# Embedding gather ordering on the Pool queue, and the Sync-queue waits that pace the scratch reloads

A Trainium2 kernel in raw Bass, reviewed for correctness before it was run.

## The reference

~~~python
import numpy as np
import jax
import jax.numpy as jnp
def _softmax(x, axis=-1):
    return jax.nn.softmax(x, axis=axis)
def _gelu(x):
    return jax.nn.gelu(x, approximate=True)
def _silu(x):
    return jax.nn.silu(x)
def _sigmoid(x):
    return jax.nn.sigmoid(x)
def _layernorm(x, axis=-1, eps=1e-05):
    m = jnp.mean(x, axis=axis, keepdims=True)
    v = jnp.var(x, axis=axis, keepdims=True)
    return (x - m) / jnp.sqrt(v + eps)
def _scatter_add(tgt, idx, src, axis=0):
    return tgt.at[idx].add(src)
def _segment_sum(src, seg, n):
    return jax.ops.segment_sum(src, seg, n)
kernel_name = 'mk_dlrm_tower_d1_rec_r8_067574'
def setup_inputs(seed: int=0):
    np.random.seed(seed)
    _w = jnp.asarray
    def _rec_inputs():
        import jax
        import jax.numpy as jnp
        _tk = jax.random.key(seed)
        dense_ctx = jax.random.normal(jax.random.fold_in(_tk, 190), (512, 16), jnp.float32)
        ids = jnp.stack([jax.random.randint(jax.random.fold_in(_tk, 200 + f), (512,), 0, v, jnp.int32) for f, v in enumerate([12500, 1000, 125000, 12500, 1250, 1250, 1250, 12500, 12500, 125000, 125000, 1250, 125000, 125000, 125000, 1000, 1000, 1250, 1000, 1250, 1250, 1250, 12500, 12500, 1000, 1000, 12500, 125000, 12500, 12500, 125000, 1000, 125000, 1250, 12500, 12500, 125000, 125000, 1250])], axis=1)
        tbl_0 = 0.05 * jax.random.normal(jax.random.fold_in(_tk, 500 + 0), (12500, 16), jnp.float32)
        tbl_1 = 0.05 * jax.random.normal(jax.random.fold_in(_tk, 500 + 1), (1000, 16), jnp.float32)
        tbl_2 = 0.05 * jax.random.normal(jax.random.fold_in(_tk, 500 + 2), (125000, 16), jnp.float32)
        tbl_3 = 0.05 * jax.random.normal(jax.random.fold_in(_tk, 500 + 3), (12500, 16), jnp.float32)
        tbl_4 = 0.05 * jax.random.normal(jax.random.fold_in(_tk, 500 + 4), (1250, 16), jnp.float32)
        tbl_5 = 0.05 * jax.random.normal(jax.random.fold_in(_tk, 500 + 5), (1250, 16), jnp.float32)
        tbl_6 = 0.05 * jax.random.normal(jax.random.fold_in(_tk, 500 + 6), (1250, 16), jnp.float32)
        tbl_7 = 0.05 * jax.random.normal(jax.random.fold_in(_tk, 500 + 7), (12500, 16), jnp.float32)
        tbl_8 = 0.05 * jax.random.normal(jax.random.fold_in(_tk, 500 + 8), (12500, 16), jnp.float32)
        tbl_9 = 0.05 * jax.random.normal(jax.random.fold_in(_tk, 500 + 9), (125000, 16), jnp.float32)
        tbl_10 = 0.05 * jax.random.normal(jax.random.fold_in(_tk, 500 + 10), (125000, 16), jnp.float32)
        tbl_11 = 0.05 * jax.random.normal(jax.random.fold_in(_tk, 500 + 11), (1250, 16), jnp.float32)
        tbl_12 = 0.05 * jax.random.normal(jax.random.fold_in(_tk, 500 + 12), (125000, 16), jnp.float32)
        tbl_13 = 0.05 * jax.random.normal(jax.random.fold_in(_tk, 500 + 13), (125000, 16), jnp.float32)
        tbl_14 = 0.05 * jax.random.normal(jax.random.fold_in(_tk, 500 + 14), (125000, 16), jnp.float32)
        tbl_15 = 0.05 * jax.random.normal(jax.random.fold_in(_tk, 500 + 15), (1000, 16), jnp.float32)
        tbl_16 = 0.05 * jax.random.normal(jax.random.fold_in(_tk, 500 + 16), (1000, 16), jnp.float32)
        tbl_17 = 0.05 * jax.random.normal(jax.random.fold_in(_tk, 500 + 17), (1250, 16), jnp.float32)
        tbl_18 = 0.05 * jax.random.normal(jax.random.fold_in(_tk, 500 + 18), (1000, 16), jnp.float32)
        tbl_19 = 0.05 * jax.random.normal(jax.random.fold_in(_tk, 500 + 19), (1250, 16), jnp.float32)
        tbl_20 = 0.05 * jax.random.normal(jax.random.fold_in(_tk, 500 + 20), (1250, 16), jnp.float32)
        tbl_21 = 0.05 * jax.random.normal(jax.random.fold_in(_tk, 500 + 21), (1250, 16), jnp.float32)
        tbl_22 = 0.05 * jax.random.normal(jax.random.fold_in(_tk, 500 + 22), (12500, 16), jnp.float32)
        tbl_23 = 0.05 * jax.random.normal(jax.random.fold_in(_tk, 500 + 23), (12500, 16), jnp.float32)
        tbl_24 = 0.05 * jax.random.normal(jax.random.fold_in(_tk, 500 + 24), (1000, 16), jnp.float32)
        tbl_25 = 0.05 * jax.random.normal(jax.random.fold_in(_tk, 500 + 25), (1000, 16), jnp.float32)
        tbl_26 = 0.05 * jax.random.normal(jax.random.fold_in(_tk, 500 + 26), (12500, 16), jnp.float32)
        tbl_27 = 0.05 * jax.random.normal(jax.random.fold_in(_tk, 500 + 27), (125000, 16), jnp.float32)
        tbl_28 = 0.05 * jax.random.normal(jax.random.fold_in(_tk, 500 + 28), (12500, 16), jnp.float32)
        tbl_29 = 0.05 * jax.random.normal(jax.random.fold_in(_tk, 500 + 29), (12500, 16), jnp.float32)
        tbl_30 = 0.05 * jax.random.normal(jax.random.fold_in(_tk, 500 + 30), (125000, 16), jnp.float32)
        tbl_31 = 0.05 * jax.random.normal(jax.random.fold_in(_tk, 500 + 31), (1000, 16), jnp.float32)
        tbl_32 = 0.05 * jax.random.normal(jax.random.fold_in(_tk, 500 + 32), (125000, 16), jnp.float32)
        tbl_33 = 0.05 * jax.random.normal(jax.random.fold_in(_tk, 500 + 33), (1250, 16), jnp.float32)
        tbl_34 = 0.05 * jax.random.normal(jax.random.fold_in(_tk, 500 + 34), (12500, 16), jnp.float32)
        tbl_35 = 0.05 * jax.random.normal(jax.random.fold_in(_tk, 500 + 35), (12500, 16), jnp.float32)
        tbl_36 = 0.05 * jax.random.normal(jax.random.fold_in(_tk, 500 + 36), (125000, 16), jnp.float32)
        tbl_37 = 0.05 * jax.random.normal(jax.random.fold_in(_tk, 500 + 37), (125000, 16), jnp.float32)
        tbl_38 = 0.05 * jax.random.normal(jax.random.fold_in(_tk, 500 + 38), (1250, 16), jnp.float32)
        _rk = jax.random.fold_in(_tk, 7)
        W_top1 = 0.0606339 * jax.random.normal(jax.random.fold_in(_tk, 801), (272, 512), jnp.float32)
        W_top2 = 0.0441942 * jax.random.normal(jax.random.fold_in(_tk, 802), (512, 256), jnp.float32)
        W_top3 = 0.0625 * jax.random.normal(jax.random.fold_in(_tk, 803), (256, 1), jnp.float32)
        b_top1 = jnp.zeros((512,), jnp.float32)
        b_top2 = jnp.zeros((256,), jnp.float32)
        return (dense_ctx, ids, tbl_0, tbl_1, tbl_2, tbl_3, tbl_4, tbl_5, tbl_6, tbl_7, tbl_8, tbl_9, tbl_10, tbl_11, tbl_12, tbl_13, tbl_14, tbl_15, tbl_16, tbl_17, tbl_18, tbl_19, tbl_20, tbl_21, tbl_22, tbl_23, tbl_24, tbl_25, tbl_26, tbl_27, tbl_28, tbl_29, tbl_30, tbl_31, tbl_32, tbl_33, tbl_34, tbl_35, tbl_36, tbl_37, tbl_38, W_top1, b_top1, W_top2, b_top2, W_top3)
    dense_ctx, ids, tbl_0, tbl_1, tbl_2, tbl_3, tbl_4, tbl_5, tbl_6, tbl_7, tbl_8, tbl_9, tbl_10, tbl_11, tbl_12, tbl_13, tbl_14, tbl_15, tbl_16, tbl_17, tbl_18, tbl_19, tbl_20, tbl_21, tbl_22, tbl_23, tbl_24, tbl_25, tbl_26, tbl_27, tbl_28, tbl_29, tbl_30, tbl_31, tbl_32, tbl_33, tbl_34, tbl_35, tbl_36, tbl_37, tbl_38, W_top1, b_top1, W_top2, b_top2, W_top3 = _rec_inputs()
    def _L0_rec_setup():
        import jax, jax.numpy as jnp
        import numpy as np
        LAYER_SIZES = [128, 128, 128]
        F0 = 39
        D = 16
        B = 256
        key = jax.random.key(seed)
        ks = jax.random.split(key, 4)
        field_nums = [F0, LAYER_SIZES[0] // 2, LAYER_SIZES[1] // 2]
        x = jax.random.normal(ks[0], (B, F0, D), dtype=jnp.float32)
        W0 = jax.random.normal(ks[1], (F0 * field_nums[0], LAYER_SIZES[0]), dtype=jnp.float32) * 0.05
        W1 = jax.random.normal(ks[2], (F0 * field_nums[1], LAYER_SIZES[1]), dtype=jnp.float32) * 0.05
        W2 = jax.random.normal(ks[3], (F0 * field_nums[2], LAYER_SIZES[2]), dtype=jnp.float32) * 0.05
        b0 = jnp.zeros((LAYER_SIZES[0],), jnp.float32)
        b1 = jnp.zeros((LAYER_SIZES[1],), jnp.float32)
        b2 = jnp.zeros((LAYER_SIZES[2],), jnp.float32)
        return {'x': x, 'W0': W0, 'W1': W1, 'W2': W2, 'b0': b0, 'b1': b1, 'b2': b2}
    _L0_rec_all = _L0_rec_setup()
    _L0_rec_in = {k: v for k, v in _L0_rec_all.items() if k in ('W0', 'W1', 'W2', 'b0', 'b1', 'b2')}
    del _L0_rec_all
    return {'dense_ctx': dense_ctx, 'ids': ids, 'tbl_0': tbl_0, 'tbl_1': tbl_1, 'tbl_2': tbl_2, 'tbl_3': tbl_3, 'tbl_4': tbl_4, 'tbl_5': tbl_5, 'tbl_6': tbl_6, 'tbl_7': tbl_7, 'tbl_8': tbl_8, 'tbl_9': tbl_9, 'tbl_10': tbl_10, 'tbl_11': tbl_11, 'tbl_12': tbl_12, 'tbl_13': tbl_13, 'tbl_14': tbl_14, 'tbl_15': tbl_15, 'tbl_16': tbl_16, 'tbl_17': tbl_17, 'tbl_18': tbl_18, 'tbl_19': tbl_19, 'tbl_20': tbl_20, 'tbl_21': tbl_21, 'tbl_22': tbl_22, 'tbl_23': tbl_23, 'tbl_24': tbl_24, 'tbl_25': tbl_25, 'tbl_26': tbl_26, 'tbl_27': tbl_27, 'tbl_28': tbl_28, 'tbl_29': tbl_29, 'tbl_30': tbl_30, 'tbl_31': tbl_31, 'tbl_32': tbl_32, 'tbl_33': tbl_33, 'tbl_34': tbl_34, 'tbl_35': tbl_35, 'tbl_36': tbl_36, 'tbl_37': tbl_37, 'tbl_38': tbl_38, 'W_top1': W_top1, 'b_top1': b_top1, 'W_top2': W_top2, 'b_top2': b_top2, 'W_top3': W_top3, 'L0_rec_W0': _L0_rec_in['W0'], 'L0_rec_W1': _L0_rec_in['W1'], 'L0_rec_W2': _L0_rec_in['W2'], 'L0_rec_b0': _L0_rec_in['b0'], 'L0_rec_b1': _L0_rec_in['b1'], 'L0_rec_b2': _L0_rec_in['b2']}
def reference(dense_ctx, ids, tbl_0, tbl_1, tbl_2, tbl_3, tbl_4, tbl_5, tbl_6, tbl_7, tbl_8, tbl_9, tbl_10, tbl_11, tbl_12, tbl_13, tbl_14, tbl_15, tbl_16, tbl_17, tbl_18, tbl_19, tbl_20, tbl_21, tbl_22, tbl_23, tbl_24, tbl_25, tbl_26, tbl_27, tbl_28, tbl_29, tbl_30, tbl_31, tbl_32, tbl_33, tbl_34, tbl_35, tbl_36, tbl_37, tbl_38, W_top1, b_top1, W_top2, b_top2, W_top3, L0_rec_W0, L0_rec_W1, L0_rec_W2, L0_rec_b0, L0_rec_b1, L0_rec_b2):
    import jax
    import jax.numpy as jnp
    def _L0_rec_ref(x, W0, W1, W2, b0, b1, b2):
        import jax, jax.numpy as jnp
        import numpy as np
        LAYER_SIZES = [128, 128, 128]
        F0 = 39
        D = 16
        B = 256
        Ws = [W0, W1, W2]
        bs = [b0, b1, b2]
        h = x
        outs = []
        n_layers = len(LAYER_SIZES)
        for i, S in enumerate(LAYER_SIZES):
            Fk = h.shape[1]
            Wr = Ws[i].reshape(F0, Fk, S)
            out = jax.nn.relu(jnp.einsum('bfd,bgd,fgs->bsd', x, h, Wr) + bs[i][None, :, None])
            if i != n_layers - 1:
                h, direct = (out[:, :S // 2], out[:, S // 2:])
            else:
                direct = out
            outs.append(direct)
        result = jnp.concatenate(outs, axis=1)
        return jnp.sum(result, axis=-1)
    e = jnp.stack([tbl_0[ids[:, 0]], tbl_1[ids[:, 1]], tbl_2[ids[:, 2]], tbl_3[ids[:, 3]], tbl_4[ids[:, 4]], tbl_5[ids[:, 5]], tbl_6[ids[:, 6]], tbl_7[ids[:, 7]], tbl_8[ids[:, 8]], tbl_9[ids[:, 9]], tbl_10[ids[:, 10]], tbl_11[ids[:, 11]], tbl_12[ids[:, 12]], tbl_13[ids[:, 13]], tbl_14[ids[:, 14]], tbl_15[ids[:, 15]], tbl_16[ids[:, 16]], tbl_17[ids[:, 17]], tbl_18[ids[:, 18]], tbl_19[ids[:, 19]], tbl_20[ids[:, 20]], tbl_21[ids[:, 21]], tbl_22[ids[:, 22]], tbl_23[ids[:, 23]], tbl_24[ids[:, 24]], tbl_25[ids[:, 25]], tbl_26[ids[:, 26]], tbl_27[ids[:, 27]], tbl_28[ids[:, 28]], tbl_29[ids[:, 29]], tbl_30[ids[:, 30]], tbl_31[ids[:, 31]], tbl_32[ids[:, 32]], tbl_33[ids[:, 33]], tbl_34[ids[:, 34]], tbl_35[ids[:, 35]], tbl_36[ids[:, 36]], tbl_37[ids[:, 37]], tbl_38[ids[:, 38]]], axis=1)
    z = _L0_rec_ref(e, L0_rec_W0, L0_rec_W1, L0_rec_W2, L0_rec_b0, L0_rec_b1, L0_rec_b2)
    z = z.reshape(z.shape[0], -1)
    h = jnp.concatenate([z, dense_ctx], axis=1)
    h = jnp.maximum(h @ W_top1 + b_top1, 0.0)
    h = jnp.maximum(h @ W_top2 + b_top2, 0.0)
    y = h @ W_top3
    return y
_drawn_inputs = setup_inputs
def setup_inputs(seed=0):
    import zlib
    import numpy as np
    out = dict(_drawn_inputs(seed))
    spreads = {'b_top1': (0.0, 0.8),
     'b_top2': (0.0, 0.8),
     'L0_rec_b0': (0.0, 0.335),
     'L0_rec_b1': (0.0, 0.483),
     'L0_rec_b2': (0.0, 0.282)}
    factors = {'tbl_0': 8.0,
     'tbl_1': 8.0,
     'tbl_2': 8.0,
     'tbl_3': 8.0,
     'tbl_4': 8.0,
     'tbl_5': 8.0,
     'tbl_6': 8.0,
     'tbl_7': 8.0,
     'tbl_8': 8.0,
     'tbl_9': 8.0,
     'tbl_10': 8.0,
     'tbl_11': 8.0,
     'tbl_12': 8.0,
     'tbl_13': 8.0,
     'tbl_14': 8.0,
     'tbl_15': 8.0,
     'tbl_16': 8.0,
     'tbl_17': 8.0,
     'tbl_18': 8.0,
     'tbl_19': 8.0,
     'tbl_20': 8.0,
     'tbl_21': 8.0,
     'tbl_22': 7.436,
     'tbl_23': 8.0,
     'tbl_24': 8.0,
     'tbl_25': 8.0,
     'tbl_26': 8.0,
     'tbl_27': 8.0,
     'tbl_28': 8.0,
     'tbl_29': 8.0,
     'tbl_30': 8.0,
     'tbl_31': 7.584,
     'tbl_32': 8.0,
     'tbl_33': 8.0,
     'tbl_34': 8.0,
     'tbl_35': 8.0,
     'tbl_36': 8.0,
     'tbl_37': 8.0,
     'tbl_38': 8.0,
     'L0_rec_W0': 6.551,
     'L0_rec_W1': 3.28,
     'dense_ctx': 6.376}
    for name, (base, spread) in spreads.items():
        noise = np.random.default_rng([zlib.crc32(name.encode()), seed]).standard_normal(out[name].shape)
        drawn = base * np.exp(spread * noise) if base else spread * noise
        out[name] = jnp.asarray(drawn.astype(out[name].dtype))
    for name, factor in factors.items():
        out[name] = (out[name] * factor).astype(out[name].dtype)
    return out
~~~

## The kernel before

This version failed with a data race:

~~~text
RaceCondition: Serialization hazard (Pool instruction with Q7 core 0 writing SBUF partitions 64-79 then Pool instruction with Q7 core 4 writing SBUF partitions 64-79): the earlier instruction is Pool instruction #6 and engine Pool is only synchronized with Pool instructions through #4 when the current instruction issues; two Q7 cores both reading, or both writing, the same 16 SBUF partitions at the same time can corrupt data and hang the Pool engine (seen on trn2 hardware). Make the Pool engine wait for the earlier instruction's completion before it issues the current one.
Earlier instruction:
I-256 :  PL Memset out=[dt.float32@w2_raw_set+166272:[[2560, 64], [1, 128]]] mode=Const constant=0  update:S[w_padded]++1
Current instruction:
I-258 :  PL TensorTensor wait:S[ids_loaded]>=32 out=[dt.int32@rows_now_set:[[10, 128], [1, 10]]] in=[dt.int32@ids_sb_set:[[160, 128], [1, 10]], dt.int32@bases_sb_set:[[10, 128], [1, 10]]] op=AluOpType.add  update:S[rows_ready]++1
~~~

~~~python
from contextlib import ExitStack
import concourse.bass as bass
from concourse import mybir
ALU = mybir.AluOpType
ACT = mybir.ActivationFunctionType
AX = mybir.AxisListType
F32 = mybir.dt.float32
F32R = mybir.dt.float32r
I32 = mybir.dt.int32
FIELDS = 39
DIM = 16
BATCH = 512
SIZE = 128
HALF = SIZE // 2
VOCAB = [12500, 1000, 125000, 12500, 1250, 1250, 1250, 12500, 12500, 125000, 125000, 1250, 125000,
         125000, 125000, 1000, 1000, 1250, 1000, 1250, 1250, 1250, 12500, 12500, 1000, 1000, 12500,
         125000, 12500, 12500, 125000, 1000, 125000, 1250, 12500, 12500, 125000, 125000, 1250]
COLS = 512
ROWS = COLS // DIM
CHUNKS = BATCH // ROWS
PER = 128 // ROWS
GATHERS = -(-FIELDS // PER)
LAST = (FIELDS - PER * (GATHERS - 1)) * ROWS
SHIFTS = 3
PAIR_ROWS = FIELDS * SHIFTS
TILES0 = 7
MIRRORED = range(1, 19)
ARRANGED = FIELDS + SHIFTS * TILES0 - 1
TILES = -(-FIELDS // 2)
PIECE = 4
PIECES = TILES // PIECE
RING = 3
MODES1 = "VFVFVFVFVF"
MODES0 = "VFVF"
MODES2 = "FVFVFVFVFV"
GROUPS1 = [(1, j, 2, m) for j, m in zip(range(0, TILES, 2), MODES1)]
GROUPS0 = [(0, j, min(2, TILES0 - j), m) for j, m in zip(range(0, TILES0, 2), MODES0)]
GROUPS2 = [(2, j, 2, m) for j, m in zip(range(0, TILES, 2), MODES2)]
GROUPS = GROUPS1 + GROUPS0 + GROUPS2
N1, N0 = len(GROUPS1), len(GROUPS0)
END1, END0 = N1 - 1, N1 + N0 - 1
LAYER0 = range(N1, N1 + N0)
GROUP_ROWS = {0: PAIR_ROWS, 1: 128, 2: 128}
PROLOGUE, FINAL = 0, CHUNKS
def earlier(g, run=None):
    if run == PROLOGUE:
        return GROUPS[N1:g]
    if run == FINAL and g > END0:
        return GROUPS0 + GROUPS[:N1] + GROUPS[END0 + 1:g]
    return GROUPS0 + GROUPS[:g]
def slot(g, run=None):
    return len(earlier(g, run)) % RING
def split_in(modes, groups=GROUPS):
    return sum(m in modes for *_, m in groups)
assert len(GROUPS) % RING == 0
def build(nc, table, ids, bases, dense, w0, w0_mirror, w1, w2, b0, b1, b2, wt1, bt1, wt2, bt2, wt3, out):
    ctx = ExitStack()
    def sb(name, shape, dt=F32):
        return ctx.enter_context(nc.sbuf_tensor(name, shape, dt))
    def ps(name):
        return ctx.enter_context(nc.psum_tensor(name, [128, COLS], F32))
    def sem(name):
        return ctx.enter_context(nc.semaphore(name))
    with ctx:
        x_scratch = nc.dram_tensor("x_scratch", [CHUNKS, ARRANGED + 1, COLS], F32, kind="Internal")
        ids_sb = sb("ids_sb", [128, CHUNKS * GATHERS], I32)
        bases_sb = sb("bases_sb", [128, GATHERS], I32)
        rows_now = sb("rows_now", [128, GATHERS], I32)
        gathered_x = sb("gathered_x", [128, GATHERS, DIM])
        w_raw = {0: sb("w0_raw", [PAIR_ROWS, TILES0, SIZE]), 1: sb("w1_raw", [128, TILES, SIZE]),
                 2: sb("w2_raw", [128, TILES, SIZE])}
        mirror = sb("mirror", [PAIR_ROWS, TILES0, SIZE])
        split_tiles, split_list = {}, []
        for layer, j, n, m in GROUPS0 + GROUPS1 + GROUPS2:
            if m != "F":
                split_list.append((layer, j, n, len(split_tiles)))
                for t in range(j, j + n):
                    split_tiles[layer, t] = len(split_tiles)
        w_hi = sb("w_hi", [128, len(split_tiles), SIZE], F32R)
        w_lo = sb("w_lo", [128, len(split_tiles), SIZE], F32R)
        bias = {0: sb("bias0", [128, 1]), 1: sb("bias1", [128, 1]), 2: sb("bias2", [128, 1])}
        x_pairs = sb("x_pairs", [128, TILES, COLS])
        x_same = sb("x_same", [PAIR_ROWS, COLS])
        x_shifted = sb("x_shifted", [PAIR_ROWS, TILES0, COLS])
        h1 = sb("h1", [128, COLS])
        h2 = sb("h2", [128, COLS])
        direct01 = sb("direct01", [128, COLS])
        direct2 = sb("direct2", [128, COLS])
        z = sb("z", [128, RING, 2, COLS])
        z_hi = sb("z_hi", [128, RING, 2, COLS], F32R)
        z_lo = sb("z_lo", [128, RING, 2, COLS], F32R)
        pooled01 = sb("pooled01", [128, BATCH])
        pooled2 = sb("pooled2", [128, BATCH])
        dense_sb = sb("dense_sb", [DIM, BATCH])
        wt1_sb = sb("wt1_sb", [128, 2, 512])
        wt1_dense = sb("wt1_dense", [DIM, 512])
        wt2_sb = sb("wt2_sb", [128, 4, 256])
        wt3_sb = sb("wt3_sb", [128, 2])
        bt1_sb = sb("bt1_sb", [128, 4])
        bt2_sb = sb("bt2_sb", [128, 2])
        top1 = x_pairs[:, 0:4, :]
        top2 = x_pairs[:, 4:6, :]
        y_sb = sb("y_sb", [128, BATCH // 128])
        acc = {0: ps("acc0"), 1: ps("acc1"), 2: ps("acc2")}
        top_acc = [ps("top_acc0"), ps("top_acc1")]
        y_acc = ps("y_acc")
        ids_loaded = sem("ids_loaded")
        rows_ready = sem("rows_ready")
        x_gathered = sem("x_gathered")
        scratch_written = sem("scratch_written")
        x_same_loaded = sem("x_same_loaded")
        x_shifted_loaded = sem("x_shifted_loaded")
        x_pairs_loaded = [sem(f"x_pairs_loaded{p}") for p in range(PIECES)]
        w_loaded = {n: sem(f"w{n}_loaded") for n in (0, 1, 2)}
        mirror_loaded = sem("mirror_loaded")
        top_loaded = sem("top_loaded")
        w0_summed = sem("w0_summed")
        w_hi_ready = sem("w_hi_ready")
        w_lo_ready = sem("w_lo_ready")
        mirror_cleared = sem("mirror_cleared")
        w_padded = sem("w_padded")
        z_ready = sem("z_ready")
        z_hi_ready = sem("z_hi_ready")
        z_lo_by_vector = sem("z_lo_by_vector")
        z_lo_by_gpsimd = sem("z_lo_by_gpsimd")
        z_used = sem("z_used")
        h1_ready = sem("h1_ready")
        h2_ready = sem("h2_ready")
        direct0_ready = sem("direct0_ready")
        direct1_ready = sem("direct1_ready")
        direct2_ready = sem("direct2_ready")
        pooled01_ready = sem("pooled01_ready")
        pooled2_ready = sem("pooled2_ready")
        top1_acc_ready = sem("top1_acc_ready")
        top1_ready = sem("top1_ready")
        top2_acc_ready = sem("top2_acc_ready")
        top2_ready = sem("top2_ready")
        y_acc_ready = sem("y_acc_ready")
        y_ready = sem("y_ready")
        out_written = sem("out_written")
        def made(i, g, run=None):
            return i * len(GROUPS) + (len(earlier(g, run)) + 1)
        def split_made(i, g, modes, run=None):
            return i * split_in(modes) + split_in(modes, earlier(g, run) + [GROUPS[g]])
        block = ctx.enter_context(nc.Block())
        @block.sync
        def _(sp):
            def write_scratch(c):
                sp.wait_ge(x_gathered, 16 * GATHERS * (c + 1))
                whole = PER * (GATHERS - 1)
                x_c = x_scratch[c, 0:whole, :].rearrange("(g f) (r d) -> (f r) g d", f=PER, d=DIM)
                sp.dma_start(x_c, gathered_x[:, 0:GATHERS - 1, :]).then_inc(scratch_written, 16)
                x_c = x_scratch[c, whole:FIELDS, :].rearrange("f (r d) -> (f r) d", d=DIM)
                sp.dma_start(x_c, gathered_x[0:LAST, GATHERS - 1, :]).then_inc(scratch_written, 16)
                again = (ARRANGED + 1 - FIELDS) // PER
                x_c = x_scratch[c, FIELDS:FIELDS + again * PER, :].rearrange(
                    "(g f) (r d) -> (f r) g d", f=PER, d=DIM)
                sp.dma_start(x_c, gathered_x[:, 0:again, :]).then_inc(scratch_written, 16)
            def load_layer0(c):
                sp.wait_ge(scratch_written, 48 * (c + 1))
                for k in range(SHIFTS):
                    rows = slice(FIELDS * k, FIELDS * (k + 1))
                    sp.dma_start(x_same[rows, :], x_scratch[c, 0:FIELDS, :]).then_inc(x_same_loaded, 16)
                    first = x_scratch[c, k:k + 1, :]
                    src = bass.AP(first.tensor, first.offset,
                                  [[COLS, FIELDS], [SHIFTS * COLS, TILES0], [1, COLS]])
                    sp.dma_start(x_shifted[rows, :, :], src).then_inc(x_shifted_loaded, 16)
            def load_pairs(c, p):
                for i in range(2):
                    first = x_scratch[c, 2 * PIECE * p + i:2 * PIECE * p + i + 1, :]
                    src = bass.AP(first.tensor, first.offset,
                                  [[0, HALF], [2 * COLS, PIECE], [1, COLS]])
                    sp.dma_start(x_pairs[HALF * i:HALF * (i + 1), PIECE * p:PIECE * (p + 1), :], src)\
                        .then_inc(x_pairs_loaded[p], 16)
            sp.dma_start(ids_sb[:, :], ids).then_inc(ids_loaded, 16)
            sp.dma_start(bases_sb[:, :], bases).then_inc(ids_loaded, 16)
            sp.dma_start(w_raw[0][:, :, :], w0).then_inc(w_loaded[0], 16)
            sp.wait_ge(mirror_cleared, 1)
            for k, t0, t1 in ((0, 1, 7), (1, 0, 6), (2, 0, 6)):
                rows = slice(FIELDS * k, FIELDS * (k + 1))
                sp.dma_start(mirror[rows, t0:t1, :], w0_mirror[rows, t0:t1, :])\
                    .then_inc(mirror_loaded, 16)
            for n, w in ((1, w1), (2, w2)):
                whole = FIELDS // 2
                sp.dma_start(w_raw[n][:, 0:whole, :],
                             w[0:128 * whole, :].rearrange("(t p) s -> p t s", p=128)).then_inc(w_loaded[n], 16)
                sp.dma_start(w_raw[n][0:HALF, whole, :], w[128 * whole:, :]).then_inc(w_loaded[n], 16)
            for n, b in ((0, b0), (1, b1), (2, b2)):
                sp.dma_start(bias[n][:, :], b.rearrange("(p a) -> p a", a=1)).then_inc(w_loaded[n], 16)
            write_scratch(0)
            load_layer0(0)
            for p in range(PIECES):
                load_pairs(0, p)
            sp.dma_start(wt1_sb[:, :, :], wt1[0:256, :].rearrange("(t p) n -> p t n", p=128)).then_inc(top_loaded, 16)
            sp.dma_start(wt1_dense[:, :], wt1[256:, :]).then_inc(top_loaded, 16)
            sp.dma_start(wt2_sb[:, :, :], wt2.rearrange("(t p) n -> p t n", p=128)).then_inc(top_loaded, 16)
            sp.dma_start(wt3_sb[:, :], wt3).then_inc(top_loaded, 16)
            sp.dma_start(bt1_sb[:, :], bt1).then_inc(top_loaded, 16)
            sp.dma_start(bt2_sb[:, :], bt2).then_inc(top_loaded, 16)
            sp.dma_start(dense_sb[:, :], dense).then_inc(top_loaded, 16)
            write_scratch(1)
            sp.wait_ge(z_ready, N0)
            load_layer0(1)
            def iteration(i, ahead):
                if ahead:
                    write_scratch(i + 2)
                    sp.wait_ge(z_ready, made(i, END0))
                    sp.wait_ge(mirror_cleared, 1)
                    load_layer0(i + 2)
                for p in range(PIECES):
                    sp.wait_ge(z_ready, made(i, END0 + PIECE // 2 * (p + 1)))
                    sp.wait_ge(mirror_cleared, 1)
                    load_pairs(i + 1, p)
            with sp.Fori(0, CHUNKS - 2) as i:
                iteration(i, True)
            iteration(CHUNKS - 2, False)
            sp.wait_ge(y_ready, 1)
            sp.dma_start(out.rearrange("(p t) a -> p (t a)", p=128), y_sb[:, :]).then_inc(out_written, 16)
            sp.wait_ge(out_written, 16)
        @block.gpsimd
        def _(pool):
            def gather(c):
                nc.gpsimd.tensor_tensor(rows_now[:, :], ids_sb[:, bass.ds(c * GATHERS, GATHERS)],
                                        bases_sb[:, :], ALU.add).then_inc(rows_ready, 1)
                pool.wait_ge(rows_ready, c + 1)
                pool.wait_ge(ids_loaded, 32)
                for g in range(GATHERS):
                    n = 128 if g < GATHERS - 1 else LAST
                    nc.gpsimd.indirect_dma_start(
                        gathered_x[0:n, g, :], None, table,
                        bass.IndirectOffsetOnAxis(ap=rows_now[0:n, g:g + 1], axis=0)).then_inc(x_gathered, 16)
            def lows(i, groups, run=None):
                for g in groups:
                    layer, _, n, m = GROUPS[g]
                    if m == "G":
                        s = slot(g, run)
                        k = GROUP_ROWS[layer]
                        pool.wait_ge(z_hi_ready, split_made(i, g, "VG", run))
                        nc.gpsimd.tensor_tensor(z_lo[0:k, s, 0:n, :], z[0:k, s, 0:n, :],
                                                z_hi[0:k, s, 0:n, :].bitcast(F32), ALU.subtract)\
                            .then_inc(z_lo_by_gpsimd, 1)
            for n in (1, 2):
                nc.gpsimd.memset(w_raw[n][HALF:, TILES - 1, :], 0.0).then_inc(w_padded, 1)
            pool.wait_ge(ids_loaded, 32)
            gather(0)
            pool.wait_ge(scratch_written, 48)
            gather(1)
            lows(0, LAYER0, PROLOGUE)
            with pool.Fori(0, CHUNKS - 2) as i:
                pool.wait_ge(scratch_written, i * 48 + 96)
                gather(i + 2)
                lows(i, range(len(GROUPS)))
            lows(CHUNKS - 2, range(len(GROUPS)))
            lows(CHUNKS - 1, [g for g in range(len(GROUPS)) if g not in LAYER0], FINAL)
        @block.vector
        def _(dve):
            def product(i, g, run=None):
                layer, j, n, m = GROUPS[g]
                s = slot(g, run)
                k = GROUP_ROWS[layer]
                if not (isinstance(i, int) and made(i, g, run) <= RING):
                    dve.wait_ge(z_used, made(i, g, run) - RING)
                if layer == 0:
                    if j == 0:
                        loads = i * 16 * SHIFTS + 16 * SHIFTS * (1 if run == PROLOGUE else 2)
                        dve.wait_ge(x_same_loaded, loads)
                        dve.wait_ge(x_shifted_loaded, loads)
                    in0, h = x_shifted[:, j:j + n, :], x_same[:, :]
                else:
                    if j % PIECE == 0:
                        dve.wait_ge(x_pairs_loaded[j // PIECE], i * 32 + 32)
                    if j == 0:
                        dve.wait_ge({1: h1_ready, 2: h2_ready}[layer], i * 2 + 2)
                    in0, h = x_pairs[:, j:j + n, :], {1: h1, 2: h2}[layer][:, :]
                nc.vector.tensor_tensor(z[0:k, s, 0:n, :], in0, h.unsqueeze(1).broadcast_to([k, n, COLS]),
                                        ALU.mult).then_inc(z_ready, 1)
            def low(i, g, run=None):
                layer, _, n, m = GROUPS[g]
                if m != "V":
                    return
                s = slot(g, run)
                k = GROUP_ROWS[layer]
                dve.wait_ge(z_hi_ready, split_made(i, g, "VG", run))
                nc.vector.tensor_tensor(z_lo[0:k, s, 0:n, :], z[0:k, s, 0:n, :],
                                        z_hi[0:k, s, 0:n, :].bitcast(F32), ALU.subtract)\
                    .then_inc(z_lo_by_vector, 1)
            def pool01(i):
                dve.wait_ge(direct0_ready, i + 1)
                dve.wait_ge(direct1_ready, i + 1)
                nc.vector.tensor_reduce(pooled01[:, bass.ds(i * ROWS, ROWS)],
                                        direct01[:, :].rearrange("p (r d) -> p r d", d=DIM),
                                        AX.X, ALU.add).then_inc(pooled01_ready, 1)
            def pool2(i):
                dve.wait_ge(direct2_ready, i + 1)
                nc.vector.tensor_reduce(pooled2[:, bass.ds(i * ROWS, ROWS)],
                                        direct2[:, :].rearrange("p (r d) -> p r d", d=DIM),
                                        AX.X, ALU.add).then_inc(pooled2_ready, 1)
            def iteration(i, run=None, first=False):
                todo = [g for g in range(len(GROUPS)) if not (run == FINAL and g in LAYER0)]
                for n, g in enumerate(todo):
                    product(i, g, run)
                    if n:
                        low(i, todo[n - 1], run)
                    if g == 4 and not first:
                        pool2(i - 1)
                    if g == END0 + 2:
                        pool01(i)
                low(i, todo[-1], run)
            nc.vector.memset(mirror[:, :, :], 0.0).then_inc(mirror_cleared, 1)
            dve.wait_ge(mirror_loaded, 48)
            dve.wait_ge(w_loaded[0], 32)
            nc.vector.tensor_tensor(w_raw[0][:, :, :], w_raw[0][:, :, :], mirror[:, :, :], ALU.add)\
                .then_inc(w0_summed, 1)
            for n, (layer, t, m, q) in enumerate(split_list):
                k = GROUP_ROWS[layer]
                dve.wait_ge(w_hi_ready, n + 1)
                nc.vector.tensor_tensor(w_lo[0:k, q:q + m, :], w_raw[layer][:, t:t + m, :],
                                        w_hi[0:k, q:q + m, :].bitcast(F32), ALU.subtract).then_inc(w_lo_ready, 1)
            for g in LAYER0:
                product(0, g, PROLOGUE)
                if g > LAYER0[0]:
                    low(0, g - 1, PROLOGUE)
            low(0, END0, PROLOGUE)
            iteration(0, first=True)
            with dve.Fori(1, CHUNKS - 1) as i:
                iteration(i)
            iteration(CHUNKS - 1, FINAL)
            pool2(CHUNKS - 1)
            dve.wait_ge(y_acc_ready, 1)
            nc.vector.tensor_copy(y_sb[:, :], y_acc[:, 0:BATCH // 128]).then_inc(y_ready, 1)
        @block.scalar
        def _(act):
            def high(i, g, run=None):
                layer, _, n, m = GROUPS[g]
                if m == "F":
                    return
                s = slot(g, run)
                k = GROUP_ROWS[layer]
                act.wait_ge(z_ready, made(i, g, run))
                nc.scalar.activation(z_hi[0:k, s, 0:n, :], z[0:k, s, 0:n, :], ACT.Copy)\
                    .then_inc(z_hi_ready, 1)
            def relu(dst, layer, p0, done):
                nc.scalar.activation(dst, acc[layer][p0:p0 + HALF, :], ACT.Relu,
                                     bias=bias[layer][p0:p0 + HALF, :]).then_inc(done, 1)
            def finish0(c):
                act.wait_ge(z_used, made(0, END0, PROLOGUE) if isinstance(c, int) and c == 0 else
                            made(c - 1, END0))
                relu(h1[0:HALF, :], 0, 0, h1_ready)
                relu(h1[HALF:, :], 0, 0, h1_ready)
            def finish0_direct(c, first=False):
                if not first:
                    act.wait_ge(pooled01_ready, c)
                relu(direct01[HALF:, :], 0, HALF, direct0_ready)
            def finish1(c):
                act.wait_ge(z_used, made(c, END1))
                relu(h2[HALF:, :], 1, HALF, h2_ready)
                relu(h2[0:HALF, :], 1, HALF, h2_ready)
                relu(direct01[0:HALF, :], 1, 0, direct1_ready)
            def finish2(c, run=None):
                act.wait_ge(z_used, made(c, len(GROUPS) - 1, run))
                act.wait_ge(pooled2_ready, c)
                nc.scalar.activation(direct2[:, :], acc[2][:, :], ACT.Relu, bias=bias[2][:, :])\
                    .then_inc(direct2_ready, 1)
            def iteration(i, run=None, first=False):
                for g in range(len(GROUPS)):
                    if run == FINAL and g in LAYER0:
                        continue
                    high(i, g, run)
                    if g == 1 and not first:
                        finish2(i - 1)
                    if g == (END1 if run == FINAL else END1 + 2):
                        finish1(i)
                    if g == END0 + 2 and run != FINAL:
                        finish0(i + 1)
                        finish0_direct(i + 1)
            act.wait_ge(w0_summed, 1)
            for n, (layer, t, m, q) in enumerate(split_list):
                k = GROUP_ROWS[layer]
                if layer and split_list[n - 1][0] != layer:
                    act.wait_ge(w_loaded[layer], 48)
                    act.wait_ge(w_padded, layer)
                nc.scalar.activation(w_hi[0:k, q:q + m, :], w_raw[layer][:, t:t + m, :], ACT.Copy)\
                    .then_inc(w_hi_ready, 1)
            for g in LAYER0:
                high(0, g, PROLOGUE)
            finish0(0)
            finish0_direct(0, first=True)
            iteration(0, first=True)
            with act.Fori(1, CHUNKS - 1) as i:
                iteration(i)
            iteration(CHUNKS - 1, FINAL)
            finish2(CHUNKS - 1, FINAL)
            act.wait_ge(top_loaded, 16 * 7)
            for m in range(4):
                act.wait_ge(top1_acc_ready, m + 1)
                nc.scalar.activation(top1[:, m, :], top_acc[m % 2][:, :], ACT.Relu,
                                     bias=bt1_sb[:, m:m + 1]).then_inc(top1_ready, 1)
            for m in range(2):
                act.wait_ge(top2_acc_ready, m + 1)
                nc.scalar.activation(top2[:, m, :], top_acc[m % 2][:, :], ACT.Relu,
                                     bias=bt2_sb[:, m:m + 1]).then_inc(top2_ready, 1)
        @block.tensor
        def _(pe):
            def group(i, g, run=None):
                layer, j, n, m = GROUPS[g]
                s = slot(g, run)
                k = GROUP_ROWS[layer]
                tiles = TILES if layer else TILES0
                if m == "F":
                    pe.wait_ge(z_ready, made(i, g, run))
                else:
                    lo_ready = {"V": z_lo_by_vector, "G": z_lo_by_gpsimd}[m]
                    pe.wait_ge(lo_ready, split_made(i, g, m, run))
                for t in range(j, j + n):
                    if m == "F":
                        parts = [(w_raw[layer][:, t, :], z)]
                    else:
                        q = split_tiles[layer, t]
                        parts = [(w_lo[0:k, q, :], z_hi), (w_hi[0:k, q, :], z_hi), (w_hi[0:k, q, :], z_lo)]
                    for u, (w, of) in enumerate(parts):
                        last = nc.tensor.matmul(acc[layer][:, :], w, of[0:k, s, t - j, :],
                                                start=(t == 0 and u == 0),
                                                stop=(t == tiles - 1 and u == len(parts) - 1))
                last.then_inc(z_used, 1)
            def iteration(i, run=None):
                for g in range(len(GROUPS)):
                    layer = GROUPS[g][0]
                    if run == FINAL and layer == 0:
                        continue
                    if g == 0:
                        pe.wait_ge(h2_ready, i * 2)
                        pe.wait_ge(direct1_ready, i)
                    if g == N1:
                        pe.wait_ge(h1_ready, i * 2 + 2)
                        pe.wait_ge(direct0_ready, i + 1)
                    if g == N1 + N0:
                        pe.wait_ge(direct2_ready, i)
                    group(i, g, run)
            pe.wait_ge(w0_summed, 1)
            pe.wait_ge(w_lo_ready, sum(layer == 0 for layer, *_ in split_list))
            for g in LAYER0:
                group(0, g, PROLOGUE)
            pe.wait_ge(w_loaded[1], 48)
            pe.wait_ge(w_loaded[2], 48)
            pe.wait_ge(w_padded, 2)
            pe.wait_ge(w_lo_ready, len(split_list))
            with pe.Fori(0, CHUNKS - 1) as i:
                iteration(i)
            iteration(CHUNKS - 1, FINAL)
            pe.wait_ge(top_loaded, 16 * 7)
            pe.wait_ge(pooled01_ready, CHUNKS)
            pe.wait_ge(pooled2_ready, CHUNKS)
            for m in range(4):
                if m >= 2:
                    pe.wait_ge(top1_ready, m - 1)
                at = slice(128 * m, 128 * (m + 1))
                a = top_acc[m % 2][:, :]
                nc.tensor.matmul(a, wt1_sb[:, 0, at], pooled01[:, :], start=True, stop=False)
                nc.tensor.matmul(a, wt1_dense[:, at], dense_sb[:, :], start=False, stop=False)
                nc.tensor.matmul(a, wt1_sb[:, 1, at], pooled2[:, :], start=False, stop=True)\
                    .then_inc(top1_acc_ready, 1)
            pe.wait_ge(top1_ready, 4)
            for m in range(2):
                for t in range(4):
                    last = nc.tensor.matmul(top_acc[m][:, :], wt2_sb[:, t, 128 * m:128 * (m + 1)],
                                            top1[:, t, :], start=(t == 0), stop=(t == 3))
                last.then_inc(top2_acc_ready, 1)
            pe.wait_ge(top2_ready, 2)
            four = BATCH // 128
            for t in range(four):
                for m in range(2):
                    last = nc.tensor.matmul(y_acc[:, t:t + 1], top2[:, m, t::four], wt3_sb[:, m:m + 1],
                                            start=(m == 0), stop=(m == 1))
            last.then_inc(y_acc_ready, 1)
def kernel(**inputs):
    import numpy as np
    import concourse.bacc as bacc
    from concourse import mybir as mb
    from concourse.bass_utils import run_bass_kernel_spmd as run
    a = {k: np.asarray(v) for k, v in inputs.items()}
    table = np.concatenate([a[f"tbl_{f}"] for f in range(FIELDS)])
    starts = np.concatenate([[0], np.cumsum(VOCAB)[:-1]]).astype(np.int32)
    padded = np.zeros((BATCH, GATHERS * PER), a["ids"].dtype)
    padded[:, :FIELDS] = a["ids"]
    ids = padded.reshape(CHUNKS, ROWS, GATHERS, PER).transpose(3, 1, 0, 2).reshape(128, CHUNKS * GATHERS)
    bases = np.zeros(GATHERS * PER, np.int32)
    bases[:FIELDS] = starts
    bases = np.repeat(bases.reshape(GATHERS, PER).T, ROWS, axis=0)
    r = a["L0_rec_W0"].reshape(FIELDS, FIELDS, SIZE)
    f = np.arange(FIELDS)[None, :, None]
    s = SHIFTS * np.arange(TILES0)[None, None, :] + np.arange(SHIFTS)[:, None, None]
    other = (f + s) % FIELDS
    w0 = r[f, other].reshape(PAIR_ROWS, TILES0, SIZE)
    w0_mirror = r[other, f].reshape(PAIR_ROWS, TILES0, SIZE)
    swap = np.r_[HALF:SIZE, 0:HALF]
    wt1 = a["W_top1"][np.r_[HALF:SIZE, 0:HALF, SIZE:272]]
    given = {
        "table": table, "ids": ids, "bases": bases, "dense": a["dense_ctx"].T,
        "w0": w0, "w0_mirror": w0_mirror, "w1": a["L0_rec_W1"][:, swap], "w2": a["L0_rec_W2"],
        "b0": a["L0_rec_b0"], "b1": a["L0_rec_b1"][swap], "b2": a["L0_rec_b2"],
        "wt1": wt1, "bt1": a["b_top1"].reshape(4, 128).T, "wt2": a["W_top2"],
        "bt2": a["b_top2"].reshape(2, 128).T, "wt3": a["W_top3"].reshape(2, 128).T,
    }
    nc = bacc.Bacc("TRN2", target_bir_lowering=False, num_devices=1)
    arrays, aps = {}, {}
    for name, x in given.items():
        x = np.ascontiguousarray(x)
        arrays[name + "_dram"] = x
        aps[name] = nc.dram_tensor(name + "_dram", x.shape, mb.dt.from_np(x.dtype), kind="ExternalInput").ap()
    out = nc.dram_tensor("out_dram", (BATCH, 1), mb.dt.float32, kind="ExternalOutput").ap()
    build(nc, **aps, out=out)
    result = run(nc, [arrays], core_ids=[0])
    return result.results[0]["out_dram"]
~~~

## The change

The change separates the Pool engine's zero fills of the padded weight tiles from the first row-index addition, so that no two Q7 cores work on the same partitions at once. Inside each gather, a drain takes the place of the `rows_ready` semaphore between computing `rows_now` and issuing the ten indirect DMAs. On the Sync queue the scratch-written threshold is computed ahead of the `z_ready` wait with `snap`, and the repeated waits, on `mirror_cleared` there and on `ids_loaded` on Pool, already satisfied, are dropped.

~~~diff
--- before.py
+++ after.py
@@ -104,9 +104,8 @@
         acc = {0: ps("acc0"), 1: ps("acc1"), 2: ps("acc2")}
         top_acc = [ps("top_acc0"), ps("top_acc1")]
         y_acc = ps("y_acc")
         ids_loaded = sem("ids_loaded")
-        rows_ready = sem("rows_ready")
         x_gathered = sem("x_gathered")
         scratch_written = sem("scratch_written")
         x_same_loaded = sem("x_same_loaded")
         x_shifted_loaded = sem("x_shifted_loaded")
@@ -155,10 +154,10 @@
                 again = (ARRANGED + 1 - FIELDS) // PER
                 x_c = x_scratch[c, FIELDS:FIELDS + again * PER, :].rearrange(
                     "(g f) (r d) -> (f r) g d", f=PER, d=DIM)
                 sp.dma_start(x_c, gathered_x[:, 0:again, :]).then_inc(scratch_written, 16)
-            def load_layer0(c):
-                sp.wait_ge(scratch_written, 48 * (c + 1))
+            def load_layer0(c, written):
+                sp.wait_ge(scratch_written, written)
                 for k in range(SHIFTS):
                     rows = slice(FIELDS * k, FIELDS * (k + 1))
                     sp.dma_start(x_same[rows, :], x_scratch[c, 0:FIELDS, :]).then_inc(x_same_loaded, 16)
                     first = x_scratch[c, k:k + 1, :]
@@ -187,9 +186,9 @@
                 sp.dma_start(w_raw[n][0:HALF, whole, :], w[128 * whole:, :]).then_inc(w_loaded[n], 16)
             for n, b in ((0, b0), (1, b1), (2, b2)):
                 sp.dma_start(bias[n][:, :], b.rearrange("(p a) -> p a", a=1)).then_inc(w_loaded[n], 16)
             write_scratch(0)
-            load_layer0(0)
+            load_layer0(0, 48)
             for p in range(PIECES):
                 load_pairs(0, p)
             sp.dma_start(wt1_sb[:, :, :], wt1[0:256, :].rearrange("(t p) n -> p t n", p=128)).then_inc(top_loaded, 16)
             sp.dma_start(wt1_dense[:, :], wt1[256:, :]).then_inc(top_loaded, 16)
@@ -199,18 +198,17 @@
             sp.dma_start(bt2_sb[:, :], bt2).then_inc(top_loaded, 16)
             sp.dma_start(dense_sb[:, :], dense).then_inc(top_loaded, 16)
             write_scratch(1)
             sp.wait_ge(z_ready, N0)
-            load_layer0(1)
+            load_layer0(1, 96)
             def iteration(i, ahead):
                 if ahead:
                     write_scratch(i + 2)
+                    written = sp.snap(i * 48 + 48 * 3)
                     sp.wait_ge(z_ready, made(i, END0))
-                    sp.wait_ge(mirror_cleared, 1)
-                    load_layer0(i + 2)
+                    load_layer0(i + 2, written)
                 for p in range(PIECES):
                     sp.wait_ge(z_ready, made(i, END0 + PIECE // 2 * (p + 1)))
-                    sp.wait_ge(mirror_cleared, 1)
                     load_pairs(i + 1, p)
             with sp.Fori(0, CHUNKS - 2) as i:
                 iteration(i, True)
             iteration(CHUNKS - 2, False)
@@ -220,11 +218,10 @@
         @block.gpsimd
         def _(pool):
             def gather(c):
                 nc.gpsimd.tensor_tensor(rows_now[:, :], ids_sb[:, bass.ds(c * GATHERS, GATHERS)],
-                                        bases_sb[:, :], ALU.add).then_inc(rows_ready, 1)
-                pool.wait_ge(rows_ready, c + 1)
-                pool.wait_ge(ids_loaded, 32)
+                                        bases_sb[:, :], ALU.add)
+                pool.drain()
                 for g in range(GATHERS):
                     n = 128 if g < GATHERS - 1 else LAST
                     nc.gpsimd.indirect_dma_start(
                         gathered_x[0:n, g, :], None, table,
@@ -240,8 +237,9 @@
                                                 z_hi[0:k, s, 0:n, :].bitcast(F32), ALU.subtract)\
                             .then_inc(z_lo_by_gpsimd, 1)
             for n in (1, 2):
                 nc.gpsimd.memset(w_raw[n][HALF:, TILES - 1, :], 0.0).then_inc(w_padded, 1)
+            pool.wait_ge(w_padded, 2)
             pool.wait_ge(ids_loaded, 32)
             gather(0)
             pool.wait_ge(scratch_written, 48)
             gather(1)
~~~

## The check

The check is the build for the chip, then a run in the instruction-level simulator with its race detector on. The run must end, and the outputs must be finite and agree with the reference within bounds. The ways it can end:

A. it passes
B. a data race: two accesses to the same memory (SBUF, PSUM or DRAM) that nothing orders, a PSUM bank conflict among them
C. a semaphore race: a wait that different increments can meet, or an increment or clear that is not ordered with a wait and can change what the wait sees
D. deadlock or hang: instructions wait on each other for ever, whether the build finds the cycle, the simulator stops, or the run times out
E. NaN or inf turns up in an output or on the way
F. wrong values: finite, but they differ from the reference by more than the check allows
G. a read of memory that was never written or still holds another tile's data, or an access out of bounds
H. the build refuses the kernel: no space, an operand or instruction that the hardware rules do not allow, or a check of the builder such as low-precision accumulation
I. the chip stops the program with an error

## The review, before the run

**Reported hazard.** The memsets cover partitions 64–127, so core 0 writes 64–79. The index add covers 128 partitions, so core 4 writes 64–79. `pool.wait_ge(w_padded, 2)` now precedes `gather(0)`, and the two memsets supply exactly two increments. The memsets use the same core mapping as each other. No group has mode "G", so `lows` emits nothing and Pool has no other compute.

**rows_now.** Pool writes it and the ten indirect DMAs read it. Only `pool.drain()` orders the two now. The Trainium skill's page "PSUM — Partial Sum Buffer" says a drain waits until the engine is fully idle, so this is a real completion barrier on the issuing engine. It is also the least trusted line, because the race detector must credit a drain with no semaphore. The next overwrite of `rows_now` follows a `scratch_written` wait. That count needs SP's `x_gathered` wait for 160(c+1), so all readers have finished.

**gathered_x and scratch.**
- Each chunk adds 3×16 = 48 to `scratch_written`.
- Pool waits 48 for gather 1 and `i * 48 + 96` for gather i+2, so chunk i+1's stores out of `gathered_x` are done.
- SP's snapped value `i * 48 + 48 * 3` equals the old 48·((i+2)+1).
- The literals 48 and 96 match chunks 0 and 1.
- No later chunk can raise the count early, since its stores need a gather that Pool has not yet issued.

**Removed waits.** SP waited for `mirror_cleared` before its mirror loads, and Pool waits for `ids_loaded` once before the first gather. Both counts are monotone, so the repeats ordered nothing. A register-valued wait directly before a dynamic DMA already existed in `write_scratch`, in a version that reached simulation.

**x_same, x_shifted, x_pairs.** `load_layer0(i + 2)` follows `made(i, END0)`, which is after the last layer-0 product on chunk i+1. DVE's threshold 48(i+2) matches the loads issued. `load_pairs(i+1, p)` waits for group 15+2p, the last layer-2 reader of piece p, and each piece adds 32 per chunk.

**z ring.**
- There are 24 groups per trip and `RING` is 3, so slots repeat consistently.
- Product m waits for `z_used` m−3.
- Totals are 4 + 15·24 + 20 = 384, which equals `made(15, 23, FINAL)`.
- V groups number 12 per trip, two of them in the prologue, matching `split_made`.
- DVE reads of its own `z` go through ACT's `z_hi_ready`.

**PSUM and outputs.**
- acc0 is reused after `h1_ready` 2i+2 and `direct0_ready` i+1.
- acc1 is reused after `h2_ready` 2i and `direct1_ready` i.
- acc2 is reused after `direct2_ready` i.
- Each accumulator has its own bank, and six banks are used.
- `direct01[0:HALF]` is protected because ACT already waited `pooled01_ready` in the previous `finish0_direct`.

**Deadlock.**
- At g=15 ACT needs `pool01(i)`, which needs `finish1(i)` from ACT's g=11 and product 15.
- Product 15 needs PE through group 12, whose low part follows product 13.
- At g=4 DVE needs `finish2(i-1)`, which ACT issues at g=1 once PE finishes the previous trip.
- No cycle appears. The final trip omits layer 0 consistently on all engines.

**Bounds and unwritten data.** Scratch rows 0–58 are written. The largest reads are row 58 (38+18+2) and row 39 for pairs. Tile 19's upper half meets zero weights. The last gather uses 96 partitions and only those are stored. Layer 0 uses 117 partitions throughout.

**Layout and numerics.** Shifts 1–18 are mirrored, while 19 and 20 cover each other. The swapped W1 columns match the reordered `W_top1` rows. The hi/lo split keeps three products, and other groups run in fp32. SBUF use is about 172 KB per partition.

The remaining doubt is how the tools credit a bare drain and, less so, how `snap` accepts an expression.

A 0.74, B 0.11, C 0.02, D 0.04, E 0.01, F 0.03, G 0.01, H 0.03, I 0.01

Forecast: A

## The result

The version passed the check.

## Why

**Zero fills against the first index add.** The earlier run decides this place. Its message names the `w2_raw` memset with core 0 on partitions 64–79, then the add with core 4 on the same partitions, and says Pool was synchronized only through an earlier instruction. The add did carry `wait:S[ids_loaded]>=32`, but that count comes from SP's loads and says nothing about Pool's own memsets.

The new `pool.wait_ge(w_padded, 2)` needs both memset completions, and the loop `for n in (1, 2)` supplies exactly two. The memset named in the message is the second of the two. A threshold of 1 would be met by the first fill and could leave the second in flight beside the add (not run).

**`rows_now` inside a gather.** The add writes all 128 partitions, and the ten indirect DMAs take their row numbers from them. The `rows_ready` wait is gone and `pool.drain()` stands between. The drain sits after the add and before the first DMA in code order, so it covers the add in every gather. Without the drain or a semaphore wait, nothing in the code but program order would stand between the add and the DMAs (not run). The pass shows that the race detector reported nothing on this pair with the drain and no semaphore; no run without the drain shows whether it would have reported its absence.

**`rows_now` and `gathered_x` used again.** The drain before a gather's DMAs does not cover their completion, and it need not.
- Each chunk's ten gathers raise `x_gathered` by 160, and `sp.wait_ge(x_gathered, 16 * GATHERS * (c + 1))` waits for all of it before any store.
- Each chunk's three stores raise `scratch_written` by 48.
- Pool waits for 48 before `gather(1)` and for `i * 48 + 96` before `gather(i + 2)`.

When the next add starts, the previous chunk's gathers and stores have therefore landed. No later chunk can raise the count early, because its stores need a gather that Pool has not yet issued.

**The snapped threshold.** `written = sp.snap(i * 48 + 48 * 3)` equals the old 48·((i+2)+1). The loop runs i from 0 to 13, so the last value is 13·48 + 144 = 768, which is 16 chunks of 48. The calls outside the loop pass 48 and 96 for chunks 0 and 1. `iteration(CHUNKS - 2, False)` skips the branch, so `snap` is called only inside the loop. One chunk too few in the constant would let the reload read scratch rows still being stored. One too many would leave SP waiting for stores it has not issued (neither run).

**The dropped waits.** SP waits for `mirror_cleared` before the mirror loads, and Pool waits for `ids_loaded` before `gather(0)`. Neither count goes down in the printed code, so the repeats held nothing back. The waits that protect the x buffers remain: `made(i, END0)` before `load_layer0(i + 2, written)`, and `made(i, END0 + PIECE // 2 * (p + 1))` before each `load_pairs`.

**What the evidence does not settle.** The earlier run stopped at Pool's first add, so it shows nothing about the loops. All the edits were then run together. No run shows whether the old `rows_ready` wait would also have passed once the memsets were ordered, or whether the dropped repeats had served the build. The margin to the numeric bound is not shown either.

## On a chip

No chip run is shown. The Trainium skill's page "PSUM — Partial Sum Buffer" says a drain waits for the engine to go fully idle, which supports `pool.drain()` as a barrier, but a simulator pass does not show that the eight Q7 cores' writes to `rows_now` are visible to the descriptor generation that follows on silicon.

## The review in hindsight

The forecast was right. Two steps decided it. One was matching the two memset increments to `pool.wait_ge(w_padded, 2)`, placed before the add that the earlier message names. The other was treating the drain as a completion barrier for `rows_now`, while `scratch_written` and `x_gathered` cover the next overwrite. The check of `i * 48 + 48 * 3` against the old expression settled the Sync side.

One supporting argument was weaker than it sounds. The review excused the dropped waits partly because a register-valued wait before a dynamic DMA existed "in a version that reached simulation". That run stopped at Pool's first gather, and the loop trips lie beyond it. It is evidence that the build accepted the form, not that the form ran correctly. The stronger ground, which the review also gave, is that both counts had already been met earlier on the same queue. The review rightly kept its remaining doubt on the drain and on `snap`.

## What to carry to other kernels

When a semaphore is replaced by a drain, check separately what orders the asynchronous DMAs issued after it, because the drain before them does not. When a threshold is rewritten or a wait removed, put the first and last loop values into both forms and find the earlier wait on the same queue that already met the removed one.
